# A change to a kernel

A Trainium2 kernel in raw Bass. Each change is traced through the code before it is run; then its result is given, and at the end why.

## The inputs

From the reference program:

~~~python
kernel_name = 'mk_conv_preact_d2_conv_nhwc256_r2_d50e73'
~~~

The reference program's inputs, by name, type and shape:

~~~text
x: float32 [32, 56, 56, 128]
L0_conv_qkv_weight: float32 [384, 128]
L0_conv_qkv_bias: float32 [384]
L0_conv_proj_weight: float32 [128, 128]
L0_conv_proj_bias: float32 [128]
L0_conv_rel_pos_table: float32 [169, 8]
L1_conv_w: float32 [3, 3, 128, 128]
L1_conv_pruning_mask: float32 [1152, 128]
~~~

## The kernel

This version passes the check below. Parts that the changes do not touch are left out, as marked.

~~~python
from contextlib import ExitStack
from itertools import product
import concourse.bass as bass
from concourse import mybir
ALU = mybir.AluOpType
ACT = mybir.ActivationFunctionType
AX = mybir.AxisListType
F32 = mybir.dt.float32
F16 = mybir.dt.float16
I32 = mybir.dt.int32
RMAX = bass.bass_isa.ReduceOp.max
IMGS, H, W, C = 32, 56, 56, 128
WIN, SHIFT, HEADS = 7, 3, 8
N = WIN * WIN
HD = C // HEADS
ROWS = H // WIN
NWIN = W // WIN
WP = NWIN // 2
PAIRS = HEADS // 2
UNITS = ROWS * PAIRS
ODD = 64
QP = ODD + N
RT = WIN * W
PT_SLOTS = 6
OUT_SLOTS = 2
SUM_COLS = 2 * N
SUM_PARTS = NWIN // 2
TAPS = 9
PLANES, KW = 4, 3
TILE_ROWS = 8
TILES = H // TILE_ROWS
TP = TILE_ROWS * W
TPAIRS = TILE_ROWS // 2
PP = TPAIRS * W
SUB = 4
SP_ = TP // SUB
PAD = W + 2
EPS = 1e-5
TINY = 1e-30
RSQRT_SEED = 0x5F3759DF
NEWTON = 3
WRAP = W - SHIFT
LAG_T = 2
VALUES_AT, NORMED_AT, SPLIT_AT = 5, 8, 9
MID, END = 0, 1
PROJ_AT = 9
G2_JOBS = ((6, END), (7, MID))
NORM2_AT = 9
VHI_AT, VLO_AT = 10, 12
TIN_JOBS = ((10, END), (12, END), (14, MID), (14, END), (15, MID), (17, MID), (18, END))
G1_JOBS = ((21, MID), (22, END))
NORM1_AT, HI_AT, LO_AT = 23, 24, 26
CONV_AT, CONV_STEPS = 12, 4
TOUT_LAG = 0
PLANE_ORDER = (1, 0, 2, 3)
CONV_PARTS = ((0, 2, 4), (3, 4, 5), (2, 2, 2), (6, 6, 0))
STEADY = 2
def live(i, shift=0):
    return not isinstance(i, int) or 0 <= i + shift < IMGS
def need(eng, sem, value):
    if not isinstance(value, int) or value > 0:
        eng.wait_ge(sem, value)
def misc_jobs(i):
    jobs = []
    for r in range(ROWS):
        turn, u = divmod(PROJ_AT + PAIRS * r, UNITS)
        if live(i, -turn):
            jobs.append(((u, END), "proj", r))
# ... lines 69 to 76 left out
def tile_done(k):
    return divmod(CONV_AT + CONV_STEPS * (k + 1) - 1, UNITS)
def tile_turned(k):
    return divmod(CONV_AT + CONV_STEPS * (k + 1) + TOUT_LAG, UNITS)
def half_done(k):
    return divmod(CONV_AT + CONV_STEPS * (k + 1) - 2, UNITS)
def misc_number(i, kind, index):
    if isinstance(i, int):
        before, order = sum(len(misc_jobs(j)) for j in range(-1, i)), misc_jobs(i)
    else:
        order = misc_jobs(STEADY)
        before = i * len(order) + (sum(len(misc_jobs(j)) for j in range(-1, STEADY)) - STEADY * len(order))
    return before + [job[1:] for job in order].index((kind, index))
def misc_at(i, u, places=(MID, END)):
    return [job[1:] for job in misc_jobs(i if isinstance(i, int) else STEADY) if job[0][0] == u and job[0][1] in places]
def row_of(i, u, first):
    r, rest = divmod(u - first, PAIRS)
    turn, r = divmod(r, ROWS)
    return (i + turn) * ROWS + r if rest == 0 and live(i, turn) else None
def roll_pieces(rows, row0=0):
    cut = min(max(WRAP - row0, 0), rows)
    for a, b in ((0, cut), (cut, rows)):
        for c, d in ((0, WRAP), (WRAP, W)):
            if b > a:
                yield slice(a, b), slice(c, d), (row0 + a + SHIFT) % H, (c + SHIFT) % W
def build_block(nc, x, wqkv, bqkv, wproj, bproj, table, wconv, prune, ident_d, group_d, parity_d, mask_d, out):
    with ExitStack() as ctx:
        def sb(name, shape, dt=F32):
            return ctx.enter_context(nc.sbuf_tensor(name, shape, dt))
        def pb(name, shape):
            return ctx.enter_context(nc.psum_tensor(name, shape, F32))
        def sem(name):
            return ctx.enter_context(nc.semaphore(name))
        scores_ps = pb("scores_ps", [128, 2, 512])
# ... lines 111 to 115 left out
        ident = sb("ident", [128, 128])
# ... lines 117 to 130 left out
        bias = sb("bias", [128, 2, PAIRS, WP, 2, N])
# ... lines 132 to 145 left out
        x_out = sb("x_out", [SP_, OUT_SLOTS * SUB, C])
        q = sb("q", [128, 2, NWIN, N])
        k = sb("k", [128, 2, NWIN, 2, N])
        v = sb("v", [128, 2, NWIN, PAIRS, 2 * HD])
        s_sb = sb("s_sb", [128, 4, WP, 2, N])
        s_max = sb("s_max", [128, 4, 2 * WP])
        probs = sb("probs", [128, 2, WP, 2, ODD])
        probsT = sb("probsT", [128, PT_SLOTS, NWIN, N])
        recip = sb("recip", [128, SUM_COLS])
        recip_wide = sb("recip_wide", [128, RT])
        o_sb = sb("o_sb", [128, WIN, W])
        oT_hi = sb("oT_hi", [128, WIN, W], F16)
        oT_lo = sb("oT_lo", [128, WIN, W], F16)
        recip_dram = nc.dram_tensor("recip_dram", (2, HEADS, RT), F32).ap()
# ... lines 160 to 194 left out
        qkv_ready, qkv_free = sem("qkv_ready"), sem("qkv_free")
        dve_held, pool_held = sem("dve_held"), sem("pool_held")
        scores_ready = sem("scores_ready")
        biased = sem("biased")
        max_ready = sem("max_ready")
        sub_ready = sem("sub_ready")
        probs_ready = sem("probs_ready")
        probsT_ready = sem("probsT_ready")
# ... lines 203 to 206 left out
        o_ready = sem("o_ready")
        oT_hi_ready, oT_lo_ready = sem("oT_hi_ready"), sem("oT_lo_ready")
# ... lines 209 to 219 left out
        out_tiles = out.rearrange("n (t a) w c -> n t (a w) c", t=TILES).rearrange("n t (s p) c -> n t p s c", p=SP_)
        def flat(t):
            return t[:].rearrange("p a b -> p (a b)")
        wc_raw = flat(x_of[1])[:, 0:TAPS * C].rearrange("p (t c) -> p t c", c=C)
# ... lines 224 to 239 left out
        block = ctx.enter_context(nc.Block())
        def over_images(eng, body, after_first=lambda: None):
            for i in range(-1, IMGS + 2):
                body(i)
                if i == -1:
                    after_first()
        @block.sync
        def _(sp):
# ... lines 248 to 261 left out
            span = 2 * WIN - 1
            for half in range(2):
                for r1 in range(WIN):
                    src = bass.AP(tensor=table.tensor, offset=table.offset + r1 * span * HEADS,
                                  ap=[[HEADS, WIN], [span * HEADS, WIN], [1, WIN * HEADS]])
                    p0 = ODD * half + r1 * WIN
                    sp.dma_start(rel_rev[p0:p0 + WIN].rearrange("p (r c) h -> p r (c h)", c=WIN), src)\
                        .then_inc(const_in, 16)
            def body(i):
                for u in range(UNITS):
                    row = row_of(i, u, VALUES_AT + 1)
                    if row is not None:
                        sp.wait_ge(recip_ready, row + 1)
                        need(sp, recip_wide_in, 16 * (row - 1))
                        sp.dma_start(recip_dram[row % 2].rearrange("h (a n) -> (h a) n", a=SUM_PARTS),
                                     recip[0:128:4, :]).then_inc(recip_out, 16)
                        need(sp, o_ready, row)
                        sp.wait_ge(recip_out, 16 * (row + 1))
                        slot = recip_dram[row % 2]
                        sp.dma_start(recip_wide[:], bass.AP(tensor=slot.tensor, offset=slot.offset,
                                                            ap=[[RT, HEADS], [0, HD], [1, RT]]))\
                            .then_inc(recip_wide_in, 16)
                    for kind, t in misc_at(i, u):
                        if kind == "tin" and live(i, 2):
                            sp.wait_ge(misc_ready, misc_number(i, kind, t) + 1)
                            sp.dma_start(x_in[:, t * SUB:(t + 1) * SUB, :], x_tiles[i + 2, t]).then_inc(x_loaded[t], 16)
                        if kind == "tout":
                            img = i - 1 - tile_turned(t)[0]
                            sp.wait_ge(misc_free, misc_number(i, kind, t) + 1)
                            slot = (img * TILES + t) % OUT_SLOTS
                            sp.dma_start(out_tiles[img, t], x_out[:, slot * SUB:(slot + 1) * SUB, :])\
                                .then_inc(x_stored[slot], 16)
            over_images(sp, body)
            for slot in range(OUT_SLOTS):
                sp.wait_ge(x_stored[slot], 16 * (IMGS * TILES // OUT_SLOTS))
        @block.gpsimd
        def _(pool):
# ... lines 299 to 303 left out
            for e in range(2):
                for copy in range(PAIRS):
                    diagonal = flat(head_ones)[ODD * e:ODD * e + ODD, e * HD + copy::2 * HD + PAIRS]
                    nc.gpsimd.memset(diagonal, 1.0).then_inc(head_consts, 1)
                pool.wait_ge(head_consts, 1 + PAIRS * (e + 1))
            pool.wait_ge(const_in, 16 * N_CONST)
            for m in range(N):
# ... lines 311 to 317 left out
                def then(ins):
                    done[0] += 1
                    ins.then_inc(gn.newton, 1)
                    pool.wait_ge(gn.newton, img * (4 * NEWTON + 1) + done[0])
# ... lines 322 to 330 left out
            def body(i):
                for u in range(UNITS):
                    if live(i):
                        pool.wait_ge(max_ready, i * UNITS + u + 1)
                        s = s_sb[0:QP, u % 4].rearrange("p w h m -> p (w h) m")
                        top = s_max[0:QP, u % 4].unsqueeze(2).to_broadcast((QP, 2 * WP, N))
                        nc.gpsimd.tensor_tensor(s, s, top, ALU.subtract).then_inc(sub_ready, 1)
                    for gn, jobs, shift in ((gn1, G1_JOBS, 1), (gn2, G2_JOBS, -1)):
                        if u == jobs[1][0] + 1 and live(i, shift):
                            newton(gn, i + shift)
                    t, half = divmod(u - NORM2_AT, 2)
                    if 0 <= t < TILES and live(i, -1):
                        number = (i - 1) * TILES + t
                        if half == 0:
                            if t == 0:
                                pool.wait_ge(gn2.ready, i)
                                need(pool, plane_ready, (i - 1) * TILES * 2)
                                if live(i):
                                    pool.wait_ge(tok_lo_ready, (i + 1) * ROWS)
                                pool.sem_inc(pool_held, 1)
                            y0, y1 = t * TILE_ROWS + (t > 0), min((t + 1) * TILE_ROWS + 1, H)
                            nc.gpsimd.tensor_scalar(x_n[:, 1 + y0:1 + y1, :], x_of[(i - 1) % 3][:, y0:y1, :], gn2.y[:], gn2.shift[:],
                                                    ALU.mult, ALU.add).then_inc(gn2.applied, 1)
                            pool.wait_ge(gn2.applied, number + 1)
                            need(pool, plane_lo_ready, ((i - 1) * TILES + max(t - 1, 0)) * 2)
                        rows = x_n[:].rearrange("p (r a) w -> p r a w", a=2)
                        d = [rows[:, t * TPAIRS + j // 2:(t + 1) * TPAIRS + j // 2, j % 2, :] for j in range(4)]
                        sums = ((d[0], d[2], ALU.subtract), (d[1], d[2], ALU.add),
                                (d[2], d[1], ALU.subtract), (d[1], d[3], ALU.subtract))
                        for j in (2 * half, 2 * half + 1):
                            last = nc.gpsimd.tensor_tensor(plane[:, t % 2, j], *sums[j])
                        last.then_inc(plane_ready, 1)
                    row = u - NORM1_AT
                    if 0 <= row < ROWS and live(i, 1):
                        if row == 0:
                            pool.wait_ge(gn1.ready, i + 2)
                            need(pool, plane_ready, i * TILES * 2)
                            pool.sem_inc(pool_held, 1)
                        for rows, cols, y0, x0 in roll_pieces(WIN, row * WIN):
                            n, m = rows.stop - rows.start, cols.stop - cols.start
                            rows = slice(1 + row * WIN + rows.start, 1 + row * WIN + rows.stop)
                            last = nc.gpsimd.tensor_scalar(x_n[:, rows, cols], x_of[(i + 1) % 3][:, y0:y0 + n, x0:x0 + m],
                                                           gn1.y[:], gn1.shift[:], ALU.mult, ALU.add)
                        last.then_inc(gn1.applied, 1)
            over_images(pool, body)
        @block.scalar
        def _(act):
            act.wait_ge(scales_ready, 1)
            act.wait_ge(zeroed, 1)
            def exp_unit(i, g, slot):
                act.wait_ge(sub_ready, g + 1)
                need(act, probsT_ready, g - 1)
                nc.scalar.activation(probs[0:QP, slot % 2, :, :, 0:N], s_sb[0:QP, slot % 4], ACT.Exp)\
                    .then_inc(probs_ready, 1)
            def evacuate_probsT(i, g, slot):
                act.wait_ge(probsT_ready, g + 1)
                if g >= PT_SLOTS:
                    act.wait_ge(attn_ready, (g - PT_SLOTS) // PAIRS + 1)
                nc.scalar.copy(probsT[:, g % PT_SLOTS], probsT_ps[:].rearrange("p (w n) -> p w n", n=ODD)[:, :, 0:N])\
                    .then_inc(probsT_sb, 1)
            def misc(i, u, place):
                for kind, t in misc_at(i, u, (place,)):
                    number = misc_number(i, kind, t)
                    if kind == "tin":
                        act.wait_ge(misc_ready, number + 1)
                        need(act, conv_out, (i - 2) * TILES + t + 1)
                        nc.scalar.copy(flat(x_of[(i + 1) % 3])[:, t * TP:(t + 1) * TP].rearrange("c (s p) -> c s p", s=SUB),
                                       misc_ps[:].rearrange("c (s p) -> c s p", s=SUB)[:, :, 0:SP_])\
                            .then_inc(misc_free, 1)
                    if kind == "tout":
                        img = i - 1 - tile_turned(t)[0]
                        act.wait_ge(misc_ready, number + 1)
                        turn, slot = divmod(img * TILES + t, OUT_SLOTS)
                        need(act, x_stored[slot], 16 * turn)
                        nc.scalar.copy(x_out[:, slot * SUB:(slot + 1) * SUB, :],
                                       misc_ps[0:SP_, :].rearrange("p (s c) -> p s c", s=SUB))\
                            .then_inc(misc_free, 1)
            def body(i):
                for u in range(UNITS):
                    if live(i, 0 if u >= 1 else -1):
                        exp_unit(i, i * UNITS + (u - 1), u - 1)
                    for t in range(TILES):
                        turn, at = half_done(t)
                        if u == at and live(i, -1 - turn):
                            number = (i - 1 - turn) * TILES + t
                            act.wait_ge(conv_half, number + 1)
                            need(act, conv_sums, number * 4)
                            if number == 0:
                                act.wait_ge(scaled_bias_ready, 1)
                            nc.scalar.activation(m_1[:], conv_ps[:, 1, 0:PP], ACT.Identity, bias=scaled_bias[:])\
                                .then_inc(m1_ready, 1)
                    if live(i, 0 if u >= LAG_T else -1):
                        evacuate_probsT(i, i * UNITS + (u - LAG_T), u - LAG_T)
                    row = row_of(i, u, NORMED_AT)
                    if row is not None:
                        act.wait_ge(o_ready, row + 1)
                        need(act, oT_lo_ready, row)
                        nc.scalar.copy(flat(oT_hi), flat(o_sb)).then_inc(oT_hi_ready, 1)
                    misc(i, u, MID)
                    r, j = divmod(u, PAIRS)
                    if live(i, 0 if r < ROWS - 1 else 1):
                        number, slot = (i * ROWS + (r + 1)) * 4 + j, (r + 1) % 2
                        act.wait_ge(qkv_ready, number + 1)
                        tokens = qkv_ps[:, 0:RT].rearrange("p (w n) -> p w n", n=N)
                        if j == 0:
                            last = nc.scalar.activation(q[:, slot], tokens, ACT.Identity, bias=q_bias[:], scale=q_scale[:])
                        elif j == 1:
                            for e in range(2):
                                last = nc.scalar.activation(k[:, slot, :, e, :], tokens, ACT.Identity,
                                                            bias=k_bias[:, e:e + 1], scale=k_scale[:, e:e + 1])
                        else:
                            parts = ([(0, 4, 0, 0), (0, 4, 1, 1)] if j == 2 else
                                     [(0, 4, 4, 0), (0, 3, 5, 1), (3, 1, 0, 1)])
                            vals = qkv_ps[:].rearrange("p (w a e d) -> p w a e d", w=NWIN // 2, e=2, d=HD)
                            for b, n, w0, e in parts:
                                half = slice(ODD * e, ODD * e + ODD)
                                last = nc.scalar.copy(v[half, slot, w0:w0 + n, :, e * HD:(e + 1) * HD],
                                                      vals[half, b:b + n, :, e, :])
                        last.then_inc(qkv_free, 1)
                    misc(i, u, END)
                    row = u - HI_AT
                    if 0 <= row < ROWS and live(i, 1):
                        act.wait_ge(gn1.applied, (i + 1) * ROWS + row + 1)
                        need(act, qkv_ready, (i * ROWS + row + 1) * 4)
                        nc.scalar.copy(
                            tok_hi[:, row * NWIN:(row + 1) * NWIN, 0:N].rearrange("p w (r c) -> p w r c", c=WIN),
                            x_n[:, 1 + row * WIN:1 + (row + 1) * WIN, :].rearrange("p r (w c) -> p w r c", c=WIN))\
                            .then_inc(tok_hi_ready, 1)
                    t, half = divmod(u - VHI_AT, 2)
                    if 0 <= t < TILES and live(i, -1):
                        act.wait_ge(plane_ready, ((i - 1) * TILES + t) * 2 + half + 1)
                        need(act, conv_ready, (i - 2) * TILES + t + 1)
                        two = slice(2 * half, 2 * half + 2)
                        nc.scalar.copy(plane_hi[:, two, t * TPAIRS:(t + 1) * TPAIRS, 1:W + 1], plane[:, t % 2, two])\
                            .then_inc(plane_hi_ready, 1)
            over_images(act, body)
        @block.vector
        def _(dve):
            done = [0]
            def step(ins):
                done[0] += 1
                ins.then_inc(setup_v, 1)
                dve.wait_ge(setup_v, done[0])
# ... lines 474 to 550 left out
            def norm_first(gn, img):
                dve.wait_ge(gn.stat, (img + 1) * gn.stats.shape[1])
                need(dve, gn.applied, img * gn.uses)
                dve.sem_inc(dve_held, 1)
                vec.bn_aggr(gn.mv[:], gn.stats[:].rearrange("p a b -> p (a b)"))\
                    .then_inc(gn.mv_raw if gn is gn2 else gn.mv_ready, 1)
                if gn is gn2:
                    dve.wait_ge(gn2.mv_raw, img + 1)
                    vec.tensor_tensor(gn2.mv[:, 0:1], gn2.mv[:, 0:1], out_bias[:], ALU.add).then_inc(gn2.mv_ready, 1)
            def norm_second(gn, img, number):
                dve.wait_ge(misc_ready, number + 1)
                vec.tensor_copy(gn.mean[:], misc_ps[:, 0:1]).then_inc(misc_free, 1)
                dve.wait_ge(misc_free, number + 1)
                dve.wait_ge(gn.mv_ready, img + 1)
                vec.tensor_tensor(gn.dev[:], gn.mv[:, 0:1], gn.mean[:], ALU.subtract).then_inc(gn.var_ready, 1)
                dve.wait_ge(gn.var_ready, img * 3 + 1)
                for c in range(2):
                    vec.scalar_tensor_tensor(out=gn.var[:, c:c + 1], in0=gn.dev[:], scalar=gn.dev[:], in1=gn.mv[:, 1:2],
                                             op0=ALU.mult, op1=ALU.add).then_inc(gn.var_ready, 1)
            def norm_third(gn, img, number, steps):
                dve.wait_ge(misc_ready, number + 1)
                n = [0]
                def then(ins):
                    n[0] += 1
                    ins.then_inc(gn.ready_steps, 1)
                    dve.wait_ge(gn.ready_steps, img * steps + n[0])
                vec.tensor_scalar(gn.ve[:], misc_ps[:, 0:1], EPS, None, ALU.add).then_inc(misc_free, 1)
                dve.wait_ge(misc_free, number + 1)
                then(vec.tensor_scalar(gn.half[:], gn.ve[:], -0.5, None, ALU.mult))
                then(vec.tensor_scalar(gn.t[:].bitcast(I32), gn.ve[:].bitcast(I32), 1, None, ALU.logical_shift_right))
                then(vec.tensor_scalar(gn.y[:].bitcast(I32), gn.t[:].bitcast(I32), -1.0, float(RSQRT_SEED), ALU.mult, ALU.add))
            norm_steps = 3
            def body(i):
                for u in range(UNITS):
                    row = row_of(i, u, VALUES_AT + 1)
                    if row is not None:
                        dve.wait_ge(attn_ready, row + 1)
                        need(dve, recip_out, 16 * row)
                        vec.reciprocal(recip[:], attn_ps[:, RT:RT + SUM_COLS]).then_inc(recip_ready, 1)
                    row = row_of(i, u, NORMED_AT)
                    if row is not None:
                        dve.wait_ge(recip_wide_in, 16 * (row + 1))
                        vec.tensor_tensor(o_sb[:].rearrange("p r (w c) -> p w r c", c=WIN),
                                          attn_ps[:, 0:RT].rearrange("p (w r c) -> p w r c", r=WIN, c=WIN),
                                          recip_wide[:].rearrange("p (w r c) -> p w r c", r=WIN, c=WIN), ALU.mult)\
                            .then_inc(o_ready, 1)
                    row = row_of(i, u, SPLIT_AT)
                    if row is not None:
                        dve.wait_ge(oT_hi_ready, row + 1)
                        vec.tensor_tensor(flat(oT_lo), flat(o_sb), flat(oT_hi), ALU.subtract).then_inc(oT_lo_ready, 1)
                    if live(i):
                        g = i * UNITS + u
                        dve.wait_ge(scores_ready, g + 1)
                        need(dve, probs_ready, g - 3)
                        edge = int(u // PAIRS == ROWS - 1)
                        vec.tensor_tensor(s_sb[0:QP, u % 4].rearrange("p w h m -> p (w h m)"),
                                          scores_ps[0:QP, u % 2, 0:WP * 2 * N],
                                          bias[0:QP, edge, u % PAIRS].rearrange("p w h m -> p (w h m)"), ALU.add)\
                            .then_inc(biased, 1)
                        dve.wait_ge(biased, g + 1)
                        vec.tensor_reduce(s_max[0:QP, u % 4], s_sb[0:QP, u % 4].rearrange("p w h m -> p (w h) m"),
                                          AX.X, ALU.max).then_inc(max_ready, 1)
                    t, half = divmod(u - VLO_AT, 2)
                    if 0 <= t < TILES and live(i, -1):
                        dve.wait_ge(plane_hi_ready, ((i - 1) * TILES + t) * 2 + half + 1)
                        two, at = slice(2 * half, 2 * half + 2), slice(t * TPAIRS, (t + 1) * TPAIRS)
                        vec.tensor_tensor(plane_lo[:, two, at, 1:W + 1], plane[:, t % 2, two],
                                          plane_hi[:, two, at, 1:W + 1], ALU.subtract).then_inc(plane_lo_ready, 1)
                    for t in range(TILES):
                        turn, at = half_done(t)
                        if u == at and live(i, -1 - turn):
                            number = (i - 1 - turn) * TILES + t
                            dve.wait_ge(m1_ready, number + 1)
                            need(dve, conv_sums, number * 4)
                            vec.tensor_tensor(m_sum[:], m_1[:], conv_ps[:, 0, 0:PP], ALU.add).then_inc(conv_sums, 1)
                    for kind, t in misc_at(i, u - 1):
                        if kind == "tin":
                            dve.wait_ge(misc_free, misc_number(i, kind, t) + 1)
                            vec.bn_stats(gn1.stats[:, t, :], flat(x_of[(i + 1) % 3])[:, t * TP:(t + 1) * TP]).then_inc(gn1.stat, 1)
                            if t == TILES - 1:
                                norm_first(gn1, i + 1)
                    for kind, t in misc_at(i, u):
                        number = misc_number(i, kind, t)
                        if kind == "proj":
# ... lines 635 to 637 left out
                            if t == 0:
                                dve.wait_ge(gn1.applied, (img + 1) * ROWS)
                            pieces = list(roll_pieces(WIN, t * WIN))
                            proj = misc_ps[:, 0:RT].rearrange("p (r w) -> p r w", w=W)
# ... lines 642 to 660 left out
                    for t in range(TILES):
                        turn, at = tile_done(t)
                        if u == at and live(i, -1 - turn):
# ... lines 664 to 671 left out
                            vec.tensor_tensor(y[0], m[2].rearrange("p (r w) -> p r w", w=W),
                                              m_sum[:].rearrange("p (r w) -> p r w", w=W), ALU.add).then_inc(conv_sums, 1)
                            dve.wait_ge(conv_sums, number * 4 + 2)
                            vec.tensor_tensor(y[1], m_diff[:].rearrange("p (r w) -> p r w", w=W),
# ... lines 676 to 680 left out
                            vec.scalar_tensor_tensor(out=result[:], in0=conv_y[:].rearrange("p r a w -> p (r a w)"),
                                                     scalar=wc_scale[:], in1=flat(x_of[img % 3])[:, t * TP:(t + 1) * TP],
                                                     op0=ALU.mult, op1=ALU.add).then_inc(conv_out, 1)
                    turn, row = divmod(u - LO_AT, UNITS)
                    if row < ROWS and live(i, 1 + turn):
                        dve.wait_ge(tok_hi_ready, (i + 1 + turn) * ROWS + row + 1)
                        at = slice(row * NWIN, (row + 1) * NWIN)
                        vec.tensor_tensor(
# ... lines 689 to 692 left out
            def channel_scales():
                dve.wait_ge(setup_pe, 5)
                step(vec.tensor_copy(wc_scale[:], conv_ps[:, 0, 0:1]))
                step(vec.reciprocal(scaled_bias[:], wc_scale[:]))
                step(vec.tensor_tensor(scaled_bias[:], scaled_bias[:], out_bias[:], ALU.mult))
                dve.sem_inc(scaled_bias_ready, 1)
            over_images(dve, body, channel_scales)
        @block.tensor
        def _(pe):
            mm = nc.tensor.matmul
            pe.wait_ge(const_in, 16 * N_CONST)
            pe.wait_ge(tap_sums, 1)
            mm(misc_ps[:, 0:C], ones, wc_sum, start=True, stop=True).then_inc(setup_pe, 1)
            pe.wait_ge(qkv_scaled, 1)
            for t in range(3):
                nc.tensor.transpose(misc_ps[:, t * C:(t + 1) * C], w_f[:, t, :], ident[:])
            nc.tensor.transpose(misc_ps[:, 3 * C:4 * C], w_in[:, 3, :], ident[:]).then_inc(setup_pe, 1)
            pe.wait_ge(proj_turned, 1)
            nc.tensor.transpose(misc_ps[:, 0:C], w_f[:, 3, :], ident[:])
            mm(misc_ps[:, C:C + 2], w_in[:, 3, :], bv2[:], start=True, stop=True).then_inc(setup_pe, 1)
            pe.wait_ge(proj_scaled, 1)
            nc.tensor.transpose(misc_ps[:, 0:C], w_in[:, 3, :], ident[:]).then_inc(setup_pe, 1)
            pe.wait_ge(scales_ready, 1)
            def three(out_ps, pairs_of_parts):
                for n, (w, t) in enumerate(pairs_of_parts):
                    last = mm(out_ps, w, t, start=(n == 0), stop=(n == 2))
                return last
            def scores(i, u):
                g, (r, pair) = i * UNITS + u, divmod(u, PAIRS)
                if pair == 0:
                    pe.wait_ge(qkv_free, (i * ROWS + r) * 4 + 2)
                need(pe, biased, g)
                for w in range(NWIN):
                    for n in range(2):
                        p0, at = ODD * (w % 2), slice((pair + n) * 32, (pair + n) * 32 + 32)
                        last = mm(scores_ps[p0:p0 + N, (u + n) % 2, (w // 2) * 2 * N:(w // 2 + 1) * 2 * N],
                                  q[at, r % 2, w, :], k[at, r % 2, w].rearrange("p e m -> p (e m)"),
                                  start=True, stop=True)
                        if w == NWIN - 1:
                            last.then_inc(scores_ready, 1)
            def turn_probs(i, u):
                g = i * UNITS + u
                pe.wait_ge(probs_ready, g + 1)
                need(pe, probsT_sb, g)
                for w in range(WP):
                    last = nc.tensor.transpose(probsT_ps[:, w * 128:w * 128 + QP],
                                               probs[0:QP, u % 2, w].rearrange("p e m -> p (e m)"), ident[0:QP, 0:QP])
                last.then_inc(probsT_ready, 1)
            def values(row):
                if row == 0:
                    pe.wait_ge(head_consts, 1 + 2 * PAIRS)
                pe.wait_ge(probsT_sb, (row + 1) * PAIRS)
                pe.wait_ge(qkv_free, (row + 1) * 4)
                need(pe, o_ready, row)
                for w, pair in product(range(NWIN), range(PAIRS)):
                    parts = slice(2 * HD * pair, 2 * HD * (pair + 1))
                    mm(attn_ps[parts, w * N:(w + 1) * N], v[:, row % 2, w, pair, :],
                       probsT[:, (row * PAIRS + pair) % PT_SLOTS, w, :], start=True, stop=True)
                for a, pair in product(range(SUM_PARTS), range(PAIRS)):
                    parts = slice(2 * HD * pair, 2 * HD * (pair + 1))
                    last = mm(attn_ps[parts, RT:RT + SUM_COLS], head_ones[:, a, :],
                              probsT[:, (row * PAIRS + pair) % PT_SLOTS, 2 * a:2 * a + 2, :].rearrange("p w n -> p (w n)"),
                              start=(a == 0), stop=(a == SUM_PARTS - 1))
                last.then_inc(attn_ready, 1)
            def qkv(i, u):
                r, j = divmod(u, PAIRS)
                row = (r + 1) % ROWS
                number = (i * ROWS + (r + 1)) * 4 + j
                need(pe, qkv_free, number)
                if j == 0:
                    pe.wait_ge(tok_lo_ready, i * ROWS + (r + 1) + 1)
                wins = slice(row * NWIN, (row + 1) * NWIN)
                if j < 2:
                    hi, lo = tok_hi[:, wins, 0:N], tok_lo[:, wins, 0:N]
                    last = three(qkv_ps[:, 0:RT].rearrange("p (w n) -> p w n", n=N),
                                 ((wT_hi[:, j, :], hi), (wT_hi[:, j, :], lo), (wT_lo[:, j, :], hi)))
                else:
                    runs = [(b * C, slice(0, 128), (j - 2) * 4 + b) for b in range(4)]
                    if j == 3:
                        runs[3:] = [(3 * C, slice(0, ODD), NWIN - 1), (3 * C, slice(ODD, 128), 0)]
                    for col, parts, w in runs:
                        at, width = (row * NWIN + w) * ODD, parts.stop - parts.start
                        hi, lo = (t[:].rearrange("p w n -> p (w n)")[:, at:at + width] for t in (tok_hi, tok_lo))
                        last = three(qkv_ps[parts, col:col + C],
                                     ((hi, wT_hi[:, 2, :]), (lo, wT_hi[:, 2, :]), (hi, wT_lo[:, 2, :])))
                last.then_inc(qkv_ready, 1)
            def misc(i, u, kind, t):
                number = misc_number(i, kind, t)
                need(pe, misc_free, number)
                if kind == "tin":
                    pe.wait_ge(x_loaded[t], (i + 2) * 16)
                    for s in range(SUB):
                        last = nc.tensor.transpose(misc_ps[:, s * 128:s * 128 + SP_], x_in[:, t * SUB + s, :],
                                                   ident[0:SP_, 0:SP_])
                if kind == "tout":
                    img = i - 1 - tile_turned(t)[0]
                    pe.wait_ge(conv_out, img * TILES + t + 1)
                    for s in range(SUB):
                        last = nc.tensor.transpose(misc_ps[0:SP_, s * C:(s + 1) * C], result[:, s * SP_:(s + 1) * SP_], ident[:])
                if kind == "proj":
                    pe.wait_ge(oT_lo_ready, i * ROWS + (t + 1 if u >= PROJ_AT else t + 1 - ROWS))
                    hi, lo = (o[:].rearrange("p r w -> p (r w)") for o in (oT_hi, oT_lo))
                    last = three(misc_ps[:, 0:RT], ((wT_hi[:, 3, :], hi), (wT_hi[:, 3, :], lo), (wT_lo[:, 3, :], hi)))
                if kind in ("gn1", "gn2"):
                    gn, img = (gn1, i + 1) if kind == "gn1" else (gn2, i - 1)
                    if t == 0:
                        pe.wait_ge(gn.mv_ready, img + 1)
                    else:
                        pe.wait_ge(gn.var_ready, (img + 1) * 3)
                    last = mm(misc_ps[:, 0:2], group[:], gn.mv[:] if t == 0 else gn.var[:], start=True, stop=True)
                last.then_inc(misc_ready, 1)
            def conv(i, u, place):
                turn = 0 if u >= CONV_AT else 1
                k, at = divmod(u + turn * UNITS - CONV_AT, CONV_STEPS)
                img = i - 1 - turn
                if k >= TILES or not live(img):
                    return
                first = sum(map(sum, CONV_PARTS[:at])) + sum(CONV_PARTS[at][:place])
                for n in range(first, first + CONV_PARTS[at][place]):
                    j, (part, dx) = PLANE_ORDER[n // (3 * KW)], divmod(n % (3 * KW), KW)
                    if n == 0:
                        need(pe, conv_sums, (img * TILES + k) * 4)
                    half, rest = divmod(n, 2 * 3 * KW)
                    if rest == 0:
                        pe.wait_ge(plane_hi_ready, (img * TILES + k) * 2 + half + 1)
                    if rest == 2 * KW:
                        pe.wait_ge(plane_lo_ready, (img * TILES + k) * 2 + half + 1)
                    w, p = ((wc_hi, plane_hi), (wc_lo, plane_hi), (wc_hi, plane_lo))[part]
                    last = mm(conv_ps[:, j, 0:PP].rearrange("p (r w) -> p r w", w=W), w[:, j * KW + dx, :],
                              p[:, j, k * TPAIRS:(k + 1) * TPAIRS, dx:dx + W],
                              start=(n % (3 * KW) == 0), stop=(n % (3 * KW) == 3 * KW - 1))
                    if n == 2 * 3 * KW - 1:
                        last.then_inc(conv_half, 1)
                    if n == PLANES * 3 * KW - 1:
                        last.then_inc(conv_ready, 1)
            def body(i):
                for u in range(UNITS):
                    if u % 2 == 0 and live(i):
                        scores(i, u)
                    conv(i, u, 0)
                    if live(i, 0 if u >= LAG_T else -1):
                        turn_probs(i if u >= LAG_T else i - 1, (u - LAG_T) % UNITS)
                    for job in misc_at(i, u, (MID,)):
                        misc(i, u, *job)
                    conv(i, u, 1)
                    if live(i, 0 if u // PAIRS < ROWS - 1 else 1):
                        qkv(i, u)
                    conv(i, u, 2)
                    for job in misc_at(i, u, (END,)):
                        misc(i, u, *job)
                    row = row_of(i, u, VALUES_AT)
                    if row is not None:
                        values(row)
            def channel_scales():
                pe.wait_ge(setup_done, 1)
                nc.tensor.transpose(conv_ps[:, 0, 0:C], wc_chmax, ident[:]).then_inc(setup_pe, 1)
            over_images(pe, body, channel_scales)
N_CONST = 12 + 2 * WIN
_INS = ["x", "L0_conv_qkv_weight", "L0_conv_qkv_bias", "L0_conv_proj_weight", "L0_conv_proj_bias",
# ... lines 852 to 855 left out
    ident = np.eye(C, dtype=np.float32)
# ... lines 857 to 864 left out
    for a, row in enumerate((0, ROWS - 1)):
# ... lines 866 to 870 left out
def kernel(**inputs):
# ... lines 872 to 877 left out
    for name, a in [(n, inputs[n]) for n in _INS] + list(_constants().items()):
        a = _np.ascontiguousarray(a)
        arrays[f"in_{name}_dram"] = a
        args.append(nc.dram_tensor(f"in_{name}_dram", a.shape, _mybir.dt.from_np(a.dtype), kind="ExternalInput").ap())
    args.append(nc.dram_tensor("out_0_dram", (IMGS, H, W, C), F32, kind="ExternalOutput").ap())
# ... lines 883 to 886 left out
~~~

## The check

Each version is built for the chip and then run in the instruction-level simulator with its race detector on. The run must end, and the outputs must be finite and agree with the reference within bounds. A version can fail by a data race, a semaphore race, a deadlock, NaN or inf, wrong values, a read of memory that it has not written, or a refusal by the build. The simulator fills memory that was never written with NaN and refuses most reads of bytes that still belong to an earlier tile. The race detector takes semaphore waits and drains, with what follows from them, as order. Queue order serves between TensorE's matmuls and transposes, except in the row-tile case below; on another engine it does not order a compute instruction's write after an earlier compute instruction's read, whatever the distance. It also counts as data races, when nothing orders them, two engines on one PSUM bank and 32-partition quadrant, reads included; two matmuls from different row tiles of one tiling mode into one bank and quadrant; and two Pool instructions in which different Q7 cores both read or both write the same 16 partitions, the cores being counted from each operand's start partition. A wait on an engine's compute instruction covers its earlier compute instructions. Most reads of SBUF or PSUM bytes last written under another tensor's name are refused, padding included.

## Change 1, to the kernel above

~~~diff
--- before.py
+++ after.py
@@ -40,20 +40,21 @@
 RSQRT_SEED = 0x5F3759DF
 NEWTON = 3
 WRAP = W - SHIFT
-LAG_T = 2
-VALUES_AT, NORMED_AT, SPLIT_AT = 5, 8, 9
+LAG_T = 3
+PROBS = 3
+VALUES_AT, RECIP_AT, NORMED_AT, SPLIT_AT = 7, 8, 10, 11
 MID, END = 0, 1
-PROJ_AT = 9
-G2_JOBS = ((6, END), (7, MID))
-NORM2_AT = 9
-VHI_AT, VLO_AT = 10, 12
-TIN_JOBS = ((10, END), (12, END), (14, MID), (14, END), (15, MID), (17, MID), (18, END))
+PROJ_AT = 11
+G2_JOBS = ((8, END), (9, MID))
+NORM2_AT = 10
+VHI_AT, VLO_AT = 11, 13
+TIN_JOBS = ((9, END), (10, END), (13, MID), (13, END), (14, END), (17, MID), (17, END))
 G1_JOBS = ((21, MID), (22, END))
 NORM1_AT, HI_AT, LO_AT = 23, 24, 26
-CONV_AT, CONV_STEPS = 12, 4
+CONV_AT, CONV_STEPS = 16, 4
 TOUT_LAG = 0
 PLANE_ORDER = (1, 0, 2, 3)
-CONV_PARTS = ((0, 2, 4), (3, 4, 5), (2, 2, 2), (6, 6, 0))
+CONV_PARTS = ((0, 4, 4), (6, 6, 6), (4, 3, 3), (0, 0, 0))
 STEADY = 2
 def live(i, shift=0):
     return not isinstance(i, int) or 0 <= i + shift < IMGS
@@ -93,6 +94,18 @@
     r, rest = divmod(u - first, PAIRS)
     turn, r = divmod(r, ROWS)
     return (i + turn) * ROWS + r if rest == 0 and live(i, turn) else None
+def qkv_job(i, u):
+    r, j = divmod(u, PAIRS)
+    if j < 2:
+        return live(i, 0 if r < ROWS - 1 else 1)
+    return live(i) or (i, u) == (-1, UNITS - 1)
+QKV_ORDER = {at: n for n, at in enumerate(at for at in product(range(-1, IMGS), range(UNITS)) if qkv_job(*at))}
+def qkv_number(i, u):
+    return QKV_ORDER[i, u]
+def k_number(row):
+    return qkv_number(*divmod((row - 1) * PAIRS + 1, UNITS))
+def v_number(row):
+    return qkv_number(*divmod(row * PAIRS + PAIRS - 1, UNITS))
 def roll_pieces(rows, row0=0):
     cut = min(max(WRAP - row0, 0), rows)
     for a, b in ((0, cut), (cut, rows)):
@@ -149,7 +162,7 @@
         v = sb("v", [128, 2, NWIN, PAIRS, 2 * HD])
         s_sb = sb("s_sb", [128, 4, WP, 2, N])
         s_max = sb("s_max", [128, 4, 2 * WP])
-        probs = sb("probs", [128, 2, WP, 2, ODD])
+        probs = sb("probs", [128, PROBS, WP, 2, ODD])
         probsT = sb("probsT", [128, PT_SLOTS, NWIN, N])
         recip = sb("recip", [128, SUM_COLS])
         recip_wide = sb("recip_wide", [128, RT])
@@ -269,7 +282,7 @@
                         .then_inc(const_in, 16)
             def body(i):
                 for u in range(UNITS):
-                    row = row_of(i, u, VALUES_AT + 1)
+                    row = row_of(i, u, RECIP_AT)
                     if row is not None:
                         sp.wait_ge(recip_ready, row + 1)
                         need(sp, recip_wide_in, 16 * (row - 1))
@@ -379,8 +392,8 @@
             act.wait_ge(zeroed, 1)
             def exp_unit(i, g, slot):
                 act.wait_ge(sub_ready, g + 1)
-                need(act, probsT_ready, g - 1)
-                nc.scalar.activation(probs[0:QP, slot % 2, :, :, 0:N], s_sb[0:QP, slot % 4], ACT.Exp)\
+                need(act, probsT_ready, g - PROBS + 1)
+                nc.scalar.activation(probs[0:QP, g % PROBS, :, :, 0:N], s_sb[0:QP, slot % 4], ACT.Exp)\
                     .then_inc(probs_ready, 1)
             def evacuate_probsT(i, g, slot):
                 act.wait_ge(probsT_ready, g + 1)
@@ -421,15 +434,10 @@
                                 .then_inc(m1_ready, 1)
                     if live(i, 0 if u >= LAG_T else -1):
                         evacuate_probsT(i, i * UNITS + (u - LAG_T), u - LAG_T)
-                    row = row_of(i, u, NORMED_AT)
-                    if row is not None:
-                        act.wait_ge(o_ready, row + 1)
-                        need(act, oT_lo_ready, row)
-                        nc.scalar.copy(flat(oT_hi), flat(o_sb)).then_inc(oT_hi_ready, 1)
                     misc(i, u, MID)
                     r, j = divmod(u, PAIRS)
-                    if live(i, 0 if r < ROWS - 1 else 1):
-                        number, slot = (i * ROWS + (r + 1)) * 4 + j, (r + 1) % 2
+                    if qkv_job(i, u):
+                        number, slot = qkv_number(i, u), (r + (j < 2)) % 2
                         act.wait_ge(qkv_ready, number + 1)
                         tokens = qkv_ps[:, 0:RT].rearrange("p (w n) -> p w n", n=N)
                         if j == 0:
@@ -439,19 +447,28 @@
                                 last = nc.scalar.activation(k[:, slot, :, e, :], tokens, ACT.Identity,
                                                             bias=k_bias[:, e:e + 1], scale=k_scale[:, e:e + 1])
                         else:
-                            parts = ([(0, 4, 0, 0), (0, 4, 1, 1)] if j == 2 else
-                                     [(0, 4, 4, 0), (0, 3, 5, 1), (3, 1, 0, 1)])
+                            parts = [(0, 4, 0, 0, slot), (0, 4, 1, 1, slot)]
+                            if j == 3:
+                                parts = [(0, 4, 4, 0, slot), (0, 3, 5, 1, slot)] if live(i) else []
+                                if r < ROWS - 1 or live(i, 1):
+                                    parts.append((3, 1, 0, 1, 1 - slot))
                             vals = qkv_ps[:].rearrange("p (w a e d) -> p w a e d", w=NWIN // 2, e=2, d=HD)
-                            for b, n, w0, e in parts:
+                            for b, n, w0, e, to in parts:
                                 half = slice(ODD * e, ODD * e + ODD)
-                                last = nc.scalar.copy(v[half, slot, w0:w0 + n, :, e * HD:(e + 1) * HD],
+                                last = nc.scalar.copy(v[half, to, w0:w0 + n, :, e * HD:(e + 1) * HD],
                                                       vals[half, b:b + n, :, e, :])
                         last.then_inc(qkv_free, 1)
                     misc(i, u, END)
+                    row = row_of(i, u, NORMED_AT)
+                    if row is not None:
+                        act.wait_ge(o_ready, row + 1)
+                        need(act, oT_lo_ready, row)
+                        nc.scalar.copy(flat(oT_hi), flat(o_sb)).then_inc(oT_hi_ready, 1)
                     row = u - HI_AT
                     if 0 <= row < ROWS and live(i, 1):
                         act.wait_ge(gn1.applied, (i + 1) * ROWS + row + 1)
-                        need(act, qkv_ready, (i * ROWS + row + 1) * 4)
+                        if live(i):
+                            act.wait_ge(qkv_ready, v_number(i * ROWS + row) + 1)
                         nc.scalar.copy(
                             tok_hi[:, row * NWIN:(row + 1) * NWIN, 0:N].rearrange("p w (r c) -> p w r c", c=WIN),
                             x_n[:, 1 + row * WIN:1 + (row + 1) * WIN, :].rearrange("p r (w c) -> p w r c", c=WIN))\
@@ -582,7 +599,19 @@
             norm_steps = 3
             def body(i):
                 for u in range(UNITS):
-                    row = row_of(i, u, VALUES_AT + 1)
+                    if live(i):
+                        g = i * UNITS + u
+                        dve.wait_ge(scores_ready, g + 1)
+                        need(dve, probs_ready, g - 3)
+                        edge = int(u // PAIRS == ROWS - 1)
+                        vec.tensor_tensor(s_sb[0:QP, u % 4].rearrange("p w h m -> p (w h m)"),
+                                          scores_ps[0:QP, u % 2, 0:WP * 2 * N],
+                                          bias[0:QP, edge, u % PAIRS].rearrange("p w h m -> p (w h m)"), ALU.add)\
+                            .then_inc(biased, 1)
+                        dve.wait_ge(biased, g + 1)
+                        vec.tensor_reduce(s_max[0:QP, u % 4], s_sb[0:QP, u % 4].rearrange("p w h m -> p (w h) m"),
+                                          AX.X, ALU.max).then_inc(max_ready, 1)
+                    row = row_of(i, u, RECIP_AT)
                     if row is not None:
                         dve.wait_ge(attn_ready, row + 1)
                         need(dve, recip_out, 16 * row)
@@ -598,18 +627,6 @@
                     if row is not None:
                         dve.wait_ge(oT_hi_ready, row + 1)
                         vec.tensor_tensor(flat(oT_lo), flat(o_sb), flat(oT_hi), ALU.subtract).then_inc(oT_lo_ready, 1)
-                    if live(i):
-                        g = i * UNITS + u
-                        dve.wait_ge(scores_ready, g + 1)
-                        need(dve, probs_ready, g - 3)
-                        edge = int(u // PAIRS == ROWS - 1)
-                        vec.tensor_tensor(s_sb[0:QP, u % 4].rearrange("p w h m -> p (w h m)"),
-                                          scores_ps[0:QP, u % 2, 0:WP * 2 * N],
-                                          bias[0:QP, edge, u % PAIRS].rearrange("p w h m -> p (w h m)"), ALU.add)\
-                            .then_inc(biased, 1)
-                        dve.wait_ge(biased, g + 1)
-                        vec.tensor_reduce(s_max[0:QP, u % 4], s_sb[0:QP, u % 4].rearrange("p w h m -> p (w h) m"),
-                                          AX.X, ALU.max).then_inc(max_ready, 1)
                     t, half = divmod(u - VLO_AT, 2)
                     if 0 <= t < TILES and live(i, -1):
                         dve.wait_ge(plane_hi_ready, ((i - 1) * TILES + t) * 2 + half + 1)
@@ -720,7 +737,7 @@
             def scores(i, u):
                 g, (r, pair) = i * UNITS + u, divmod(u, PAIRS)
                 if pair == 0:
-                    pe.wait_ge(qkv_free, (i * ROWS + r) * 4 + 2)
+                    pe.wait_ge(qkv_free, k_number(i * ROWS + r) + 1)
                 need(pe, biased, g)
                 for w in range(NWIN):
                     for n in range(2):
@@ -736,13 +753,13 @@
                 need(pe, probsT_sb, g)
                 for w in range(WP):
                     last = nc.tensor.transpose(probsT_ps[:, w * 128:w * 128 + QP],
-                                               probs[0:QP, u % 2, w].rearrange("p e m -> p (e m)"), ident[0:QP, 0:QP])
+                                               probs[0:QP, g % PROBS, w].rearrange("p e m -> p (e m)"), ident[0:QP, 0:QP])
                 last.then_inc(probsT_ready, 1)
             def values(row):
                 if row == 0:
                     pe.wait_ge(head_consts, 1 + 2 * PAIRS)
                 pe.wait_ge(probsT_sb, (row + 1) * PAIRS)
-                pe.wait_ge(qkv_free, (row + 1) * 4)
+                pe.wait_ge(qkv_free, v_number(row) + 1)
                 need(pe, o_ready, row)
                 for w, pair in product(range(NWIN), range(PAIRS)):
                     parts = slice(2 * HD * pair, 2 * HD * (pair + 1))
@@ -756,9 +773,8 @@
                 last.then_inc(attn_ready, 1)
             def qkv(i, u):
                 r, j = divmod(u, PAIRS)
-                row = (r + 1) % ROWS
-                number = (i * ROWS + (r + 1)) * 4 + j
-                need(pe, qkv_free, number)
+                row = (r + (j < 2)) % ROWS
+                need(pe, qkv_free, qkv_number(i, u))
                 if j == 0:
                     pe.wait_ge(tok_lo_ready, i * ROWS + (r + 1) + 1)
                 wins = slice(row * NWIN, (row + 1) * NWIN)
@@ -767,11 +783,15 @@
                     last = three(qkv_ps[:, 0:RT].rearrange("p (w n) -> p w n", n=N),
                                  ((wT_hi[:, j, :], hi), (wT_hi[:, j, :], lo), (wT_lo[:, j, :], hi)))
                 else:
-                    runs = [(b * C, slice(0, 128), (j - 2) * 4 + b) for b in range(4)]
-                    if j == 3:
-                        runs[3:] = [(3 * C, slice(0, ODD), NWIN - 1), (3 * C, slice(ODD, 128), 0)]
-                    for col, parts, w in runs:
-                        at, width = (row * NWIN + w) * ODD, parts.stop - parts.start
+                    runs = [(b * C, slice(0, 128), row * NWIN + (j - 2) * 4 + b) for b in range(4)]
+                    if j == 3 and r == ROWS - 1:
+                        runs[3:] = [(3 * C, slice(0, ODD), ROWS * NWIN - 1)] if live(i) else []
+                        if live(i, 1):
+                            runs.append((3 * C, slice(ODD, 128), 0))
+                        if not live(i):
+                            runs = runs[-1:]
+                    for col, parts, slot in runs:
+                        at, width = slot * ODD, parts.stop - parts.start
                         hi, lo = (t[:].rearrange("p w n -> p (w n)")[:, at:at + width] for t in (tok_hi, tok_lo))
                         last = three(qkv_ps[parts, col:col + C],
                                      ((hi, wT_hi[:, 2, :]), (lo, wT_hi[:, 2, :]), (hi, wT_lo[:, 2, :])))
@@ -835,14 +855,14 @@
                     for job in misc_at(i, u, (MID,)):
                         misc(i, u, *job)
                     conv(i, u, 1)
-                    if live(i, 0 if u // PAIRS < ROWS - 1 else 1):
+                    row = row_of(i, u, VALUES_AT)
+                    if row is not None:
+                        values(row)
+                    if qkv_job(i, u):
                         qkv(i, u)
                     conv(i, u, 2)
                     for job in misc_at(i, u, (END,)):
                         misc(i, u, *job)
-                    row = row_of(i, u, VALUES_AT)
-                    if row is not None:
-                        values(row)
             def channel_scales():
                 pe.wait_ge(setup_done, 1)
                 nc.tensor.transpose(conv_ps[:, 0, 0:C], wc_chmax, ident[:]).then_inc(setup_pe, 1)
~~~

### Trace

1. The diff, in order.
   - Constants: `LAG_T` 3, `PROBS` 3, new `RECIP_AT`, later stage positions, new `CONV_PARTS`.
   - New `qkv_job`, `QKV_ORDER`, `qkv_number`, `k_number`, `v_number`, which number `qkv_ready` and `qkv_free`.
   - `probs` gets three slots.
   - SP's recip step moves to `RECIP_AT`.
   - ACT: `exp_unit` uses `g % PROBS`; `oT_hi` copy moves after `misc(END)`; v copies get a target slot `to`; the tok_hi guard uses `v_number`.
   - DVE: bias add and max move to the front of each unit; recip moves to `RECIP_AT`.
   - PE: the waits are renumbered, v jobs take row r, the j == 3 run spans two rows, and `values` precedes `qkv`.

2. Numbering. `qkv_job(-1,u)` holds at u=28, 29, 31, so these are numbers 0, 1, 2. Image 0 gets all 32 units, from number 3. Image 31 loses u=28, 29 and keeps 30, 31. `k_number(0)` is divmod(-3,32) = (-1,29), number 1; `k_number(1)` is (0,1), number 4. `v_number(0)` is (0,3), number 6; `v_number(255)` is (31,31). All keys exist. PE and ACT use the same test and number, so counts agree.

3. probs. exp of g writes slot g%3, last used by g-3, and waits `probsT_ready >= g-2`, which includes unit g-3. `turn_probs` reads `g % PROBS` with its own g=i*32+u, also for u<3 where i-1 is passed. At g=32, slot 2 on both sides. The pad columns 49..63 are read by the transpose; their clearing is in left-out lines, so nothing is decided from it. Growth is 2 KiB per partition; the total cannot be formed.

4. probsT, six slots. g=4r+6 is evacuated at u=4r+9 and reuses the slot of 4r. It waits `attn_ready` r+1, posted by `values(r)` at u=4r+7. `values(r)` needs `probsT_sb` 4r+4, whose last evacuation is at u=4r+6. No cycle.

5. v contents. For r<7, j=3, b=3 loads slot 8r+7 at width 128: lower partitions give window 7 of row r, upper give window 0 of row r+1. ACT sends the upper part to `1 - slot`, window 0, e=1. At r=7 the runs split: lower slot 63, upper slot 0 of the next image. At (-1,31) `runs[-1:]` leaves the upper run, and parts is only `(3, 1, 0, 1, 0)`. At (31,31) only lower exists and the upper part is not appended. So every window of every row gets both halves.

6. Is v[1-slot] overwritten while `values` still reads it? At u=4r+3 ACT writes row r+1's window 0 into slot (r+1)%2, last read by `values(r-1)`. That runs on PE at u=4(r-1)+7=4r+3, now before `qkv(i,u)`. ACT waits that job's `qkv_ready`, which covers earlier PE instructions. The j=2 write at u=4r+2 follows `values(r-2)` at 4r-1. Closed by the moved `values` call.

7. Tokens. j=3 at r reads row r+1's window 0; `tok_lo_ready` for row r+1 was awaited at j=0, u=4r. For r=7 that is row 0 of image i+1, written at HI u=24 and LO u=26, awaited at 28. Overwriting row 7 at u=31 waits `v_number(i*8+7)+1`, job (i,31), already evacuated by ACT in that unit. Row 0 at u=24 waits job (i,3). Each row's q, k and window-0 reads precede its own last v job. tok_lo follows through `tok_hi_ready`.

8. q and k keep slot (r+1)%2. They are written after jobs that follow row r-1's scores on PE. `scores` waits the k evacuation, which covers q.

9. oT_hi against proj. `proj(r-1)` sits at u=4r+7 END, now after `values(r)`, so `attn_ready` no longer covers it. Can ACT overwrite oT_hi(r) at u=4r+10 while PE reads? ACT waits `o_ready` r+1, from a DVE multiply at 4r+10. DVE has by then passed its proj(r-1) step at 4r+7, which consumes the misc_ps result; that branch's wait is among the left-out lines. The DVE's next gn or proj work on the same chain also needs it: the next PE misc job waits `misc_free`, number by number. Printed code shows no break here. oT_lo at 4r+11 follows the same step.

10. o_sb on DVE: the multiply of r must follow the split read of r-1 at u=4r+7. DVE waits `biased` at u=4r+8, and a wait on an own instruction covers earlier ones. In image 32 no `biased` remains, but proj's PE job waited `oT_lo_ready` before posting `misc_ready`. The split reads o_sb after `oT_hi_ready`, whose ACT copy waited `o_ready`.

11. DVE reordering and deadlock. Bias add of u needs scores, issued by PE at even u after `biased` g, and exp of g-4. Recip at 4r+8 needs PE's 4r+7. SP copies at 4r+8. Split at 4r+11 needs ACT's end of 4r+10. Proj at 4r+11 END needs the split, earlier in the same DVE unit. All waits point backwards.

12. Conv. Parts sum 8+18+10+0=36. n=17 falls in step 1, u=17+4k; ACT's m_1 is at 18+4k. n=35 falls in step 2; DVE finishes at 19+4k. The next tile's n=0 is at u=20+4k place 1 and waits `conv_sums`. Tile 6 runs at u=8..10 of the next body, done at 11, turned at 12. Image 31 ends inside i=33, which the loop has.

13. Planes. Pool makes (t,half) at u=10+2t+half, ACT at 11, DVE at 13. Pool tile t half 0 waits the plane_lo of t-2, whose second half is at DVE u=2t+10, needing only ACT's 2t+8. plane_hi tile 6 at u=23 waits conv tile 6 of the previous image, finished at u=10. The Pool's last norm2 half is at u=23 and NORM1 row 0 at the same u comes later in the body, waiting `plane_ready` i*14, just reached. newton for gn2 at u=10 precedes norm2 in the body.

14. Misc jobs. proj lands at 11..31, 3, 7, matching `u >= PROJ_AT`. gn2 at 8 END follows proj 7; 9 MID follows. tin tile 6 at 17 END needs conv_out of image i-2 tile 6 at u=11. gn1 statistics end at u=18, before 21. tout at u=8 shares a unit with gn2; both engines follow `misc_number`. The sort is in left-out `misc_jobs`.

15. PSUM. attn_ps is rewritten only after `o_ready` row; qkv_ps after `qkv_free`; the conv planes read at half time (1, 0) are not those being written (2, 3). The Trainium skill counts collisions per bank and quadrant; these waits keep engines apart on attn_ps and qkv_ps, and conv planes 0 and 1 lie in another bank than planes 2 and 3.

16. Weighing. No fault follows from the printed lines. The riskiest new access is the window-0 write into the other v slot, closed by `values` standing before `qkv` and ACT's `act.wait_ge(qkv_ready, number + 1)`. The remaining doubt is the unseen proj wait and the clearing of the third probs slot. The forecast is a pass.

Verdict before the run: it passes the check (chance of passing: 85 in 100).

### Result

The version passed the check. It also gave the right result on a Trainium2 chip.

## Why change 1 passed

A near version deadlocked:

~~~text
DeadlockException: Deadlock detected!
simulate(): machine quiescent with 41 timeline(s) still parked — deadlock:
  core 0 I-208: parked on SemWait { wait: SyncWait { sync_type: semaphore, id: 153, ant_name: Some("recip_ready"), wait_mode: sem_ge_imm, wait_value: Some(14), wait_reg: None }, receive_overhead_ns: 0 }
  core 0 I-23617: parked on SemWait { wait: SyncWait { sync_type: semaphore, id: 164, ant_name: Some("plane_hi_ready"), wait_mode: sem_ge_imm, wait_value: Some(12), wait_reg: None }, receive_overhead_ns: 7 }
[cut]
~~~

From that version to this one:

~~~diff
--- before.py
+++ after.py
@@ -47,6 +47,6 @@
 PROJ_AT = 11
 G2_JOBS = ((8, END), (9, MID))
-NORM2_AT = 12
-VHI_AT, VLO_AT = 13, 15
+NORM2_AT = 10
+VHI_AT, VLO_AT = 11, 13
 TIN_JOBS = ((9, END), (10, END), (13, MID), (13, END), (14, END), (17, MID), (17, END))
 G1_JOBS = ((21, MID), (22, END))
~~~

The tightest place is the Pool queue at u = 23. NORM1 row 0 runs `need(pool, plane_ready, i * TILES * 2)`, and Pool itself posts `plane_ready`. With `NORM2_AT = 10` the last half is at u = 10 + 13 = 23, and its block stands before the NORM1 block. At i = 1 the count is therefore already 14 when 14 is awaited. The rule is in the code: a queue cannot pass a wait that only its own later instruction meets.

The near version has `NORM2_AT = 12`. The last half then falls at u = 25, and at i = 1, u = 23 only 12 of 14 have been posted, so Pool stops. ACT stops at u = 24 on `gn1.applied` for `HI_AT`, before the copy that would post the twelfth `plane_hi_ready`. That fits the park on 12, likely DVE's plane_lo subtract for t = 5, half 1 at u = 26. DVE then never reaches u = 28, where recip row 13 would raise `recip_ready` to 14, the other printed park. The Pool instruction is not among the printed lines. In this version `VHI_AT, VLO_AT = 11, 13` move with the Pool stage.

The trace in hindsight. The forecast was right. Step 13 decided it: "The Pool's last norm2 half is at u=23 and NORM1 row 0 at the same u comes later in the body". Step 16 ranked the v slot as riskier, and step 6 closes that. Step 9 leaned on left-out lines, though a printed wait serves while scores run: DVE's `dve.wait_ge(scores_ready, g + 1)` at u = 4r+8 covers PE's proj(r-1) at 4r+7, ahead of the multiply at 4r+10. Steps 3 and 14 also left parts to unseen lines. The pass settles, for the checker, the pad columns of the third probs slot and the unseen proj wait; the right result on the chip was reported separately.

To carry over. When stage positions in a software pipeline move, compute the last trip of each stage that posts a semaphore. Check that it comes no later in the same queue than the wait for the full count, as with `NORM2_AT` plus 13 against `NORM1_AT`.
